# A change to a kernel

A Trainium2 kernel in raw Bass. Each change is traced through the code before it is run; then its result is given, and at the end why.

## The inputs

From the reference program:

~~~python
kernel_name = 'mk_flamingo_gated_d2_seqx_r4_31cd4d'
~~~

The reference program's inputs, by name, type and shape:

~~~text
x: float32 [8, 512, 256]
ctx_1024: float32 [8, 64, 256]
fside_BxSxS2_0: float32 [8, 512, 64]
mask_BxS_ff1: float32 [8, 512]
mask_BxS2_ik0: int32 [8, 64]
g_xattn: float32 [2]
g_ffn: float32 [2]
L0_xattn_Wq: float32 [256, 256]
L0_xattn_bq: float32 [256]
L0_xattn_Wk: float32 [256, 256]
L0_xattn_bk: float32 [256]
L0_xattn_Wv: float32 [256, 256]
L0_xattn_bv: float32 [256]
L0_xattn_beta_risk: float32 []
L0_xattn_beta_prio: float32 []
L0_xattn_beta_impl: float32 []
L0_ffn_Wg_s: float32 [512, 256]
L0_ffn_Wu_s: float32 [512, 256]
L0_ffn_Wd_s: float32 [256, 512]
L0_ffn_Wg: float32 [8, 512, 256]
L0_ffn_Wu: float32 [8, 512, 256]
L0_ffn_Wd: float32 [8, 256, 512]
L0_ffn_Wr: float32 [8, 256]
L0_ffn_rb: float32 [8]
L1_xattn_Ws: float32 [256, 256]
L1_xattn_W: float32 [256, 256]
L1_xattn_w: float32 [256, 1]
L1_xattn_b: float32 [1, 256]
L1_xattn_Wcw: float32 [1, 256]
L1_xattn_bcw: float32 [1]
L1_xattn_Wcb: float32 [1, 256]
L1_xattn_bcb: float32 [1]
L1_ffn_ternary_weight: int32 [256, 256]
L1_ffn_bias: float32 [256]
L1_ffn_act_scale: float32 []
~~~

## The kernel

This version passes the check below. Parts that the changes do not touch are left out, as marked.

~~~python
from contextlib import ExitStack
import concourse.bass as bass
from concourse import mybir
F32 = mybir.dt.float32
BF16 = mybir.dt.bfloat16
I32 = mybir.dt.int32
U32 = mybir.dt.uint32
ALU = mybir.AluOpType
ACT = mybir.ActivationFunctionType
AX = mybir.AxisListType.X
P = 128
LN_EPS = 1e-5
# ... lines 13 to 18 left out
GROUPS = [[0], [1, 2], [3, 4], [5, 6], [7]]
class Lane:
    def __init__(self, sem):
        self.sem, self.count, self.ops, self.seen, self.last = sem, 0, [], {}, None
    def wait(self, *tokens):
        for sem, value in tokens:
            if self.seen.get(sem.name, 0) < value:
                self.seen[sem.name] = value
                self.ops.append(lambda e, s=sem, v=value: e.wait_ge(s, v))
    def do(self, instruction, *after):
        self.wait(*after)
        self.count += 1
        self.ops.append(lambda e: instruction(e).then_inc(self.sem, 1))
        self.last = (self.sem, self.count)
        return self.last
    def then(self, instruction, *after):
        return self.do(instruction, self.last, *after)
    def quiet(self, instruction):
        self.ops.append(instruction)
    def dma(self, transfer, gate, *after):
        self.wait(*after)
        gate.count += 16
        self.ops.append(lambda e: transfer(e).then_inc(gate.sem, 16))
        return (gate.sem, gate.count)
class Gate:
    def __init__(self, sem):
        self.sem, self.count = sem, 0
# ... lines 46 to 53 stand in the diff
        return tokens
class Ring:
# ... lines 56 to 64 stand in the diff
def build(nc, a):
    B, S, D = a["x"].shape
    T = a["fside"].shape[2]
    E, _, I = a["WgT"].shape
    DC, IC, ST = D // P, I // P, S // P
    BT = B * T
    SCALE = float(D) ** -0.5
    EW = 2 * DC * I + IC * D
    GT = [len(g) * ST for g in GROUPS]
    RT = [2 * n + E - 1 for n in GT]
    NTM, RTM = max(GT), max(RT)
    assert sum(GROUPS, []) == list(range(B)) and D == 2 * P and T == 64 and S == 512 and I == 512
    ctx = ExitStack()
    with ctx:
        def sb(name, shape, dt=F32):
            return ctx.enter_context(nc.sbuf_tensor(name, shape, dt))
        def sem(name):
            return ctx.enter_context(nc.semaphore(name))
        def gate(name):
            return Gate(sem(name))
        expert_w = sb("expert_w", [P, E, EW])
        shared_w = sb("shared_w", [P, EW])
# ... lines 87 to 93 stand in the diff
        actT = Slot(sb("actT", [P, I]))
        rows_in = Ring([Slot(sb(f"rows_in{i}", [P, D]), gate(f"s_rows_in{i}")) for i in range(2)])
        rowsT = Ring([Slot(sb(f"rowsT{i}", [P, D])) for i in range(2)])
        rows_out = Ring([Slot(sb(f"rows_out{i}", [P, D]), gate(f"s_rows_out{i}")) for i in range(2)])
        picked = Ring([Slot(sb(f"picked{i}", [P, D]), gate(f"s_picked{i}")) for i in range(3)])
        score = Slot(sb("score", [P, ST, T]), gate("s_score"))
# ... lines 100 to 103 left out
        values = sb("values", [P, B // 2, D])
# ... lines 105 to 117 left out
        before = sb("before", [P, P])
# ... lines 119 to 128 left out
                      t=sb(f"ln_{k}_t", [P, ST])) for k in ("att", "moe0", "moe1", "mix0", "mix1", "lin")}
        sm = {k: sb(f"sm_{k}", [P, ST]) for k in ("amax", "asum", "rmax", "rsum", "ws", "bs", "A", "B", "t")}
        prob = sb("prob", [P, NTM, E])
        prob2 = sb("prob2", [P, NTM, E])
        hot = [sb(f"hot{k}", [P, NTM, E]) for k in range(2)]
        chosen = sb("chosen", [P, NTM + 1, E])
        posn = sb("posn", [P, NTM + 1, E])
        rt = sb("rt", [P, NTM, E])
        rt2 = sb("rt2", [P, E, E])
        rs = {k: sb(f"rs_{k}", [P, n]) for k, n in
              dict(best=NTM, tiles=E, base=E, pos=NTM, cum=E, eid=RTM).items()}
        cmp_id = sb("cmp_id", [P, RTM, E])
        slot_of = [[sb(f"slot_of{g}{k}", [P, NTM], U32) for k in range(2)] for g in range(2)]
# ... lines 142 to 151 stand in the diff
        at = [0]
        def temp(n, dt=F32):
            v = tail[:, at[0]:at[0] + n]
            at[0] += n
            return v.bitcast(dt) if dt is not F32 else v
        ctxT = temp(DC * BT).rearrange("p (c n) -> p c n", c=DC)
        wk, wv, wq, ws = (temp(DC * D).rearrange("p (c n) -> p c n", c=DC) for _ in range(4))
# ... lines 159 to 161 left out
        tern_i = temp(DC * D, I32).rearrange("p (c n) -> p c n", c=DC)
# ... lines 163 to 171 left out
        GX, GF, BR, ASC, BCW, BCB = 0, 2, 4, 7, 8, 9
# ... lines 173 to 202 left out
        V.wait(gates_ok)
        GX0, GX1, GF0, GF1 = (scal[:, k:k + 1] for k in (GX, GX + 1, GF, GF + 1))
# ... lines 205 to 217 left out
        def bank_for(pe=PE):
            b = misc.next()
            PE.wait(*b.take())
# ... lines 221 to 233 left out
        PE.wait(ctx_in, small_in, ident_ok, ones_ok, prep_ok)
# ... lines 235 to 237 left out
        PE.wait(V.last)
# ... lines 239 to 245 left out
        def late_prologue():
# ... lines 247 to 260 left out
            PE.wait(late_in)
# ... lines 262 to 268 left out
        def norm_stats(k, x, ok, first=0):
            s, st = ln[k], {}
# ... lines 271 to 274 left out
            def aggregate():
                V.wait(V.last)
                for i in range(ST):
                    V.do(lambda e, i=i: e.bn_aggr(s["mv"][:, first + i, :], s["stats"][:, i, :]))
            def power():
                c = V.then(lambda e: e.tensor_scalar(var, s["mv"][:, first:first + ST, 1], LN_EPS, None, ALU.add))
                st["r"] = G.do(lambda e: e.tensor_tensor(r, var, halves[:, :], ALU.pow), c)
            def newton():
                V.do(lambda e: e.tensor_tensor(t, r, r, ALU.mult), st["r"])
                V.then(lambda e: e.tensor_tensor(t, t, var, ALU.mult))
                V.then(lambda e: e.tensor_scalar(t, t, -0.5, 1.5, ALU.mult, ALU.add))
                ok[0] = V.then(lambda e: e.tensor_tensor(r, r, t, ALU.mult))
            return [stats, aggregate, power, newton]
        def normalize(k, x, i, at, stats_ok):
# ... lines 289 to 299 stand in the diff
                    b = bank_for()
                    for n, slot in enumerate(slots):
                        PE.wait(slot.ready)
                        for c in range(DC):
# ... lines 304 to 310 stand in the diff
                    box[:] = [V.last]
# ... lines 312 to 318 stand in the diff
            first = GROUPS[gi].index(b) * ST
            key = f"moe{gi % 2}"
            half = (b % 2) * T
            stats1, stats2, lnT1, lnT2 = [None], [None], [], []
            def load():
                x = xs[b] = stream.next()
                x.ready = SP.dma(lambda e: e.dma_start(x.ap[:, :, :], a["x"][b].rearrange("(i p) d -> p i d", p=P)),
                                 x.gate, *x.take())
                st["side"] = SP.dma(lambda e: e.dma_start(score.ap[:, :, :], a["fside"][b].rearrange("(i p) d -> p i d", p=P)),
                                    score.gate, *score.take())
            def arrived():
                V.wait(xs[b].ready)
                V.do(lambda e: e.tensor_scalar(score.ap[:, :, :], score.ap[:, :, :], side_w, None, ALU.mult), st["side"])
            def scores():
                bk = bank_for()
                PE.wait(*lnT1, *attn_ready)
                for i in range(ST):
# ... lines 336 to 345 stand in the diff
            def softmax():
                sc, m = score.ap, sm["amax"]
                V.then(lambda e: e.tensor_reduce(m[:, :], sc[:, :, :], AX, ALU.max))
# ... lines 349 to 355 stand in the diff
                V.then(lambda e: e.reciprocal(sm["asum"][:, :], sm["asum"][:, :]))
                st["sum"] = V.then(lambda e: e.tensor_scalar(sm["asum"][:, :], sm["asum"][:, :], GX0, None, ALU.mult))
            def turn():
                bk, w = bank_for(), st["w"]
                PE.wait(st["e"])
                for i in range(ST):
                    f = lambda e, i=i: e.transpose(bk.ap[:, i * P:(i + 1) * P], w.ap[:, i * P:(i + 1) * P], ident[:, :])
                    done = PE.do(f) if i == ST - 1 else PE.quiet(f)
                st["eT"] = A.do(lambda e: e.activation(w.ap[:, 512:1024], bk.ap[:, :], ACT.Copy), done)
                bk.free = [st["eT"]]
            def weigh(h):
                def step():
                    bk, w, x = bank_for(), st["w"], xs[b].ap
                    PE.wait(st["eT"])
                    for n in range(2):
                        i = 2 * h + n
                        f = lambda e, i=i, n=n: e.matmul(bk.ap[:, n * D:(n + 1) * D], w.ap[half:half + T, 512 + i * P:512 + (i + 1) * P],
                                                         values[half:half + T, b // 2, :], start=True, stop=True)
                        done = PE.do(f) if n else PE.quiet(f)
                    if h == 1:
                        w.free = [done]
                    for n in range(2):
                        i = 2 * h + n
                        V.do(lambda e, i=i, n=n: e.scalar_tensor_tensor(
                            out=x[:, i, :], in0=bk.ap[:, n * D:(n + 1) * D], scalar=sm["asum"][:, i:i + 1], in1=x[:, i, :],
                            op0=ALU.mult, op1=ALU.add), done, st["sum"])
                    bk.free = [V.last]
# ... lines 383 to 392 stand in the diff
                    PE.quiet(lambda e, o=o: e.matmul(o, ones[0:1, :], row_rb[0:1, :], start=True, stop=False))
                    for c in range(DC):
# ... lines 395 to 401 stand in the diff
                st["p"] = A.last
            def sigmoid():
                pr = prob[:, first:first + ST, :]
# ... lines 405 to 413 stand in the diff
            pr, p2, ch, rb = prob[:, 0:n, :], prob2[:, 0:n, :], chosen[:, 0:n, :], rt[:, 0:n, :]
            best = rs["best"][:, 0:n]
            def wide_(v):
                return v.unsqueeze(2).to_broadcast([P, n, E])
            def choose(k):
                rank = rank8[:, :].unsqueeze(1).to_broadcast([P, n, E])
                def step():
                    src, top, h = (pr, p2)[k], share[par][k][:, 0:n], hot[k][:, 0:n, :]
                    V.then(lambda e, s=src, t=top: e.tensor_reduce(t, s, AX, ALU.max))
                    V.then(lambda e, s=src, t=top: e.tensor_tensor(rb, s, wide_(t), ALU.is_equal))
                    V.then(lambda e: e.tensor_tensor(rb, rb, rank, ALU.mult))
                    V.then(lambda e: e.tensor_reduce(best, rb, AX, ALU.max))
                    V.then(lambda e, h=h: e.tensor_tensor(h, rank, wide_(best), ALU.is_equal))
                    if k == 0:
                        V.then(lambda e, h=h: e.scalar_tensor_tensor(out=p2, in0=h, scalar=-2.0, in1=pr, op0=ALU.mult, op1=ALU.add))
                return step
            def choice():
# ... lines 431 to 435 left out
            def count():
                bk = bank_for()
                PE.wait(V.last, consts_ok)
# ... lines 439 to 446 left out
            def place():
                total = posn[:, n, :]
                t2 = rt2[:, :, :]
                tiles, base, cum = (rs[k][:, :] for k in ("tiles", "base", "cum"))
# ... lines 451 to 457 left out
            def place_rows():
                pos, base = posn[:, 0:n, :], rs["base"][:, :]
                V.then(lambda e: e.tensor_tensor(pos, pos, base.unsqueeze(1).to_broadcast([P, n, E]), ALU.add))
                for k in range(2):
                    V.then(lambda e, k=k: e.tensor_tensor(rb, hot[k][:, 0:n, :], pos, ALU.mult))
                    V.then(lambda e: e.tensor_reduce(rs["pos"][:, 0:n], rb, AX, ALU.add))
                    V.then(lambda e, k=k: e.tensor_copy(slot_of[par][k][:, 0:n], rs["pos"][:, 0:n]), *gathers_done[par])
            def place_owners():
                cum = rs["cum"][:, :]
                cm = cmp_id[:, 0:R, :]
                V.then(lambda e: e.tensor_tensor(cm, cum.unsqueeze(1).to_broadcast([P, R, E]),
                                                 tile_id[:, 0:R].unsqueeze(2).to_broadcast([P, R, E]), ALU.is_le))
# ... lines 470 to 556 stand in the diff
            bg, bu = w["banks"]
            h = w["act"] = act.next()
            t = A.do(lambda e: e.activation(h.ap[:, :], bg.ap[:, :], ACT.Tanh, scale=0.5), w["gate_ok"], *h.take())
            V.do(lambda e: e.scalar_tensor_tensor(out=h.ap[:, :], in0=h.ap[:, :], scalar=1.0, in1=bg.ap[:, :],
                                                  op0=ALU.add, op1=ALU.mult), t)
            w["h"] = V.then(lambda e: e.scalar_tensor_tensor(out=h.ap[:, :], in0=h.ap[:, :], scalar=0.5, in1=bu.ap[:, :],
# ... lines 563 to 568 stand in the diff
            for c in range(IC):
# ... lines 570 to 639 stand in the diff
            stats, lnT = [None], mixT[b]
            waiting = []
            def gather(i, k):
                def step():
                    y = picked.next()
                    y.ready = G.dma(lambda e: e.indirect_dma_start(
                        out=y.ap[:, :], out_offset=None, in_=outs_dram[par][0:RT[gi] * P, :],
                        in_offset=bass.IndirectOffsetOnAxis(ap=slot_of[par][k][:, first + i:first + i + 1], axis=0)),
                        y.gate, *stored[gi].values(), *y.take())
                    waiting.append((i, k, y))
                return step
            def add():
                i, k, y = waiting.pop(0)
# ... lines 653 to 657 left out
            ahead = len(picked.slots)
            steps = order[:ahead]
            for g in order[ahead:]:
                steps += [add, g]
            steps += [add] * ahead + [lambda: V.wait(V.last)]
# ... lines 663 to 669 left out
        def feature(b, ec):
            def step():
                bk = bank_for()
                PE.wait(*mixT[b])
                for c in range(DC):
                    f = lambda e, c=c: e.matmul(bk.ap[:, :], feat_w[:, c, ec * P:(ec + 1) * P], out_work.ap[:, c * S:(c + 1) * S],
                                                start=c == 0, stop=c == DC - 1)
                    done = PE.do(f) if c == DC - 1 else PE.quiet(f)
                if ec == DC - 1:
                    out_work.free = [done]
                feat_ok[b, ec] = V.do(lambda e: e.tensor_copy(featT[ec].ap[:, :], bk.ap[:, :]), done, *feat_read[ec])
                bk.free = [feat_ok[b, ec]]
# ... lines 682 to 685 left out
        def sum_unit(u):
            b, ec, m, w, ready = u
            PE.wait(ready)
            if (ec, m) == (0, 0):
                PE.wait(*rho_bank.take())
# ... lines 691 to 697 left out
        def tanh_steps(b, ec):
            def unit(m):
                def step():
# ... lines 701 to 703 left out
                    for n in range(2):
                        t = b * T + 2 * m + n
                        z, f, c = w.ap[:, n * S:(n + 1) * S], featT[ec].ap[:, :], txtT[:, ec, t:t + 1]
                        if on_scalar:
                            ready = A.do(lambda e, z=z, f=f, c=c: e.activation(z, f, ACT.Tanh, bias=c), feat_ok[b, ec], *free)
# ... lines 709 to 712 left out
                    else:
                        ready = A.do(lambda e: e.activation(w.ap[:, :], w.ap[:, :], ACT.Tanh), V.last)
# ... lines 715 to 718 left out
            steps = [unit(m) for m in range(T // 2)]
# ... lines 720 to 725 left out
        def mix_out(b):
            st = {}
# ... lines 728 to 732 left out
            def turn():
                w, bk = st["w"], bank_for()
                PE.wait(st["ev"])
# ... lines 736 to 753 left out
            def weigh_with(out, vec):
                def step():
                    cv = vec[:, b * T:(b + 1) * T].unsqueeze(1).to_broadcast([P, ST, T])
                    V.then(lambda e: e.tensor_tensor(rho[:, :, :], rho_e[:, :, :], cv, ALU.mult))
                    V.then(lambda e: e.tensor_reduce(sm[out][:, :], rho[:, :, :], AX, ALU.add))
                    V.then(lambda e: e.tensor_tensor(sm[out][:, :], sm[out][:, :], sm["rsum"][:, :], ALU.mult))
# ... lines 760 to 772 left out
            def apply_to_x():
                V.wait(V.last)
                for i in range(ST):
                    V.do(lambda e, i=i: e.tensor_scalar(x.ap[:, i, :], x.ap[:, i, :], sm["A"][:, i:i + 1], sm["B"][:, i:i + 1],
                                                        ALU.mult, ALU.add))
                V.wait(V.last)
            def quantize(i):
                def step():
                    s, o = normalize("lin", x.ap, i, i, stats4[0]), normed.next()
                    q = out_work.ap[:, S:2 * S].bitcast(BF16)[:, i * D:(i + 1) * D]
                    V.then(lambda e: e.tensor_scalar(o.ap[:, :], s.ap[:, :], inv_step, 0.0, ALU.mult, ALU.max), *o.take())
                    V.do(lambda e: e.tensor_scalar(s.ap[:, :], s.ap[:, :], inv_step, 0.0, ALU.mult, ALU.min))
# ... lines 785 to 791 stand in the diff
                pb, q = bk.ap[:, :].bitcast(BF16), w.ap[:, S:2 * S].bitcast(BF16)
                PE.wait(V.last)
                for n in range(ST * DC):
                    f = lambda e, n=n: e.transpose(pb[:, n * P:(n + 1) * P], q[:, n * P:(n + 1) * P], identb[:, :])
                    done = PE.do(f) if n == ST * DC - 1 else PE.quiet(f)
                st["qT"] = V.do(lambda e: e.tensor_copy(w.ap[:, 0:S].bitcast(BF16), pb), done)
                bk.free = [st["qT"]]
            def linear(h):
                def step():
                    w, bk = out_work, bank_for()
                    qT = w.ap[:, 0:S].bitcast(BF16)
                    PE.wait(st["qT"])
# ... lines 804 to 817 left out
                    if h == 1:
                        slot = xs[b]
# ... lines 820 to 825 left out
        def mix(gi):
            g = GROUPS[gi]
            steps = mix_in(g[0]) + [feature(g[0], 0), feature(g[0], 1)]
            for n, b in enumerate(g):
                out = unfinished[:]
                steps += out[:1] + merge(tanh_steps(b, 0), out[1:])
                a1 = tanh_steps(b, 1)
                flush = a1.pop()
                more = []
                if n + 1 < len(g):
                    a1 = merge(a1, mix_in(g[n + 1]) + [feature(g[n + 1], 0)])
                    more = [feature(g[n + 1], 1)]
                steps += a1 + [flush] + more
                unfinished[:] = mix_out(b)
            return steps
        late_prologue()
        temps_read = [PE.last, V.last]
        experts_in = [None]
        def load_weights():
            load_expert(shared_w[:, :], a["WgsT"], a["WusT"], a["WdsT"])
            zero_rows(rows_dram[0])
            for k in range(E):
                load_expert(expert_w[:, k, :], a["WgT"][k], a["WuT"][k], a["WdT"][k], *(temps_read if k >= E - 2 else []))
            zero_rows(rows_dram[1])
            experts_in[0] = g_exp.token()
# ... lines 851 to 874 stand in the diff
        block = ctx.enter_context(nc.Block())
        for name, lane in (("sync", SP), ("gpsimd", G), ("scalar", A), ("vector", V), ("tensor", PE)):
            def body(e, lane=lane):
                for op in lane.ops:
                    op(e)
            {"sync": block.sync, "gpsimd": block.gpsimd, "scalar": block.scalar, "vector": block.vector,
             "tensor": block.tensor}[name](body)
class _Later:
    def __init__(self, xs, b):
        self.xs, self.b = xs, b
    @property
    def ap(self):
        return self.xs[self.b].ap
    def __getitem__(self, key):
        return self.xs[self.b].ap[key]
def kernel(**inputs):
# ... lines 891 to 894 left out
    B, T = i["ctx_1024"].shape[0], i["ctx_1024"].shape[1]
    D = i["x"].shape[2]
# ... lines 897 to 924 left out
~~~

## The check

Each version is built for the chip and then run in the instruction-level simulator with its race detector on. The run must end, and the outputs must be finite and agree with the reference within bounds. A version can fail by a data race, a semaphore race, a deadlock, NaN or inf, wrong values, a read of memory that it has not written, or a refusal by the build. The simulator fills memory that was never written with NaN and refuses most reads of bytes that still belong to an earlier tile.

## Change 1, to the kernel above

~~~diff
--- before.py
+++ after.py
@@ -46,8 +46,8 @@
     def token(self):
         return (self.sem, self.count)
 class Slot:
-    def __init__(self, ap, gate=None):
-        self.ap, self.gate, self.free, self.ready = ap, gate, [], None
+    def __init__(self, ap, gate=None, pool_gate=None):
+        self.ap, self.gate, self.pool_gate, self.free, self.ready = ap, gate, pool_gate, [], None
     def take(self):
         assert self.free is not None, "taken before its last user gave it back"
         tokens, self.free = self.free, None
@@ -56,9 +56,12 @@
     def __init__(self, slots):
         self.slots, self.at = slots, -1
     def next(self):
-        self.at += 1
-        slot = self.slots[self.at % len(self.slots)]
-        return slot
+        for _ in self.slots:
+            self.at += 1
+            slot = self.slots[self.at % len(self.slots)]
+            if slot.free is not None:
+                return slot
+        assert False, "all slots are held"
 def merge(*lists):
     keyed = [((i + 0.5) / len(l), n, i, s) for n, l in enumerate(lists) for i, s in enumerate(l)]
     return [s for _, _, _, s in sorted(keyed, key=lambda k: k[:3])]
@@ -87,7 +90,7 @@
         stream = Ring([Slot(sb(f"x{i}", [P, ST, D]), gate(f"s_x{i}")) for i in range(6)])
         normT = Slot(sb("normT", [P, DC * S]))
         featT = [Slot(sb(f"featT{c}", [P, S])) for c in range(DC)]
-        normed = Ring([Slot(sb(f"normed{i}", [P, D]), gate(f"s_normed{i}")) for i in range(4)])
+        normed = Ring([Slot(sb(f"normed{i}", [P, D]), gate(f"s_normed{i}"), gate(f"s_scatter{i}")) for i in range(4)])
         wide = Ring([Slot(sb(f"wide{i}", [P, 1024])) for i in range(4)])
         attn_work, out_work = Slot(sb("attn_work", [P, 1024])), Slot(sb("out_work", [P, 1024]))
         act = Ring([Slot(sb(f"act{i}", [P, I])) for i in range(2)])
@@ -142,10 +145,11 @@
         share = [[sb(f"share{g}{k}", [P, NTM]) for k in range(2)] for g in range(2)]
         owner = [sb(f"owner{g}", [P, RTM], I32) for g in range(2)]
         banks = [Slot(ctx.enter_context(nc.psum_tensor(f"bank{i}", [P, 512], F32))) for i in range(8)]
-        up_banks = Ring([(banks[0], banks[1]), (banks[2], banks[3])])
+        up_banks = [(banks[0], banks[1]), (banks[2], banks[3])]
         actT_bank, row_bank, rho_bank = banks[4], banks[5], banks[6]
         misc = Ring([banks[7], banks[0], banks[1], banks[2], banks[3], banks[4], banks[5]])
         rows_dram = [nc.dram_tensor(f"rows_by_expert{g}", (RTM * P, D), F32, kind="Internal").ap() for g in range(2)]
+        norm_dram = nc.dram_tensor("norm_rows", (NTM, P, D), F32, kind="Internal").ap()
         outs_dram = [nc.dram_tensor(f"expert_rows{g}", (RTM * P, D), F32, kind="Internal").ap() for g in range(2)]
         V, A, PE, G, SP = (Lane(sem(n)) for n in ("s_vector", "s_scalar", "s_tensor", "s_gpsimd", "s_sync"))
         tail = expert_w[:, E - 2:E, :].rearrange("p e n -> p (e n)")
@@ -289,11 +293,11 @@
             s, slot = ln[k], normed.next()
             slot.ready = V.do(lambda e: e.tensor_scalar(slot.ap[:, :], x[:, i, :], s["mv"][:, at, 0:1], s["r"][:, at:at + 1],
                                                         ALU.subtract, ALU.mult), stats_ok, *slot.take())
-            slot.free = []
+            slot.free = [slot.ready]
             return slot
         def chunks(slot):
             return slot.ap[:, :].rearrange("p (c n) -> p c n", c=DC)
-        def transpose_norm(k, x, first, stats_ok, box, target):
+        def transpose_norm(k, x, first, stats_ok, box, target, keep=None):
             def pair(h):
                 def step():
                     slots = [normalize(k, x, i, first + i, stats_ok[0]) for i in (2 * h, 2 * h + 1)]
@@ -304,7 +308,7 @@
                             f = lambda e, n=n, c=c, s=slot: e.transpose(b.ap[:, (n * DC + c) * P:(n * DC + c + 1) * P],
                                                                         s.ap[:, c * P:(c + 1) * P], ident[:, :])
                             done = PE.do(f) if c == DC - 1 else PE.quiet(f)
-                        slot.free = [done]
+                        slot.free = [done] + ([keep(2 * h + n, slot)] if keep else [])
                     out = chunks(target).rearrange("p c (i n) -> p i c n", n=P)[:, 2 * h:2 * h + 2, :, :]
                     b.free = [V.do(lambda e: e.tensor_copy(out, b.ap[:, :].rearrange("p (i c n) -> p i c n", i=2, c=DC)),
                                    done, *(target.take() if h == 0 else []))]
@@ -312,7 +316,8 @@
                 return step
             return [pair(0), pair(1)]
         xs = {}
-        moe_ok = {}
+        normT_ok = {}
+        kept, norm_read = {}, {}
         def attend(b):
             st = {}
             gi = next(i for i, g in enumerate(GROUPS) if b in g)
@@ -336,10 +341,10 @@
                     o = bk.ap[:, i * T:(i + 1) * T]
                     PE.quiet(lambda e, o=o: e.matmul(o, ones[0:1, :], row_qb[0:1, b * T:(b + 1) * T], start=True, stop=False))
                     for c in range(DC):
-                        f = lambda e, o=o, c=c, i=i: e.matmul(o, normT.ap[:, c * S + i * P:c * S + (i + 1) * P],
+                        f = lambda e, o=o, c=c, i=i: e.matmul(o, attn_work.ap[:, c * S + i * P:c * S + (i + 1) * P],
                                                               keysq[:, c, b * T:(b + 1) * T], start=False, stop=c == DC - 1)
                         done = PE.do(f) if c == DC - 1 and i == ST - 1 else PE.quiet(f)
-                normT.free = [done]
+                st["scored"] = done
                 sc = score.ap
                 bk.free = [V.do(lambda e: e.scalar_tensor_tensor(out=sc[:, :, :], in0=bk.ap[:, 0:ST * T].rearrange("p (i t) -> p i t", t=T),
                                                                  scalar=SCALE, in1=sc[:, :, :], op0=ALU.mult, op1=ALU.add), V.last, done)]
@@ -349,7 +354,7 @@
                 V.then(lambda e: e.tensor_tensor(sc[:, :, :], sc[:, :, :], m[:, :].unsqueeze(2).to_broadcast([P, ST, T]), ALU.subtract))
                 w = st["w"] = attn_work
                 ex = st["ex"] = w.ap[:, 0:ST * P].rearrange("p (i t) -> p i t", t=P)[:, :, half:half + T]
-                st["e"] = A.do(lambda e: e.activation(ex, sc[:, :, :], ACT.Exp), V.last, *w.take())
+                st["e"] = A.do(lambda e: e.activation(ex, sc[:, :, :], ACT.Exp), V.last, st["scored"])
                 score.free = [st["e"]]
             def sums():
                 V.do(lambda e: e.tensor_reduce(sm["asum"][:, :], st["ex"], AX, ALU.add), st["e"])
@@ -383,10 +388,14 @@
                 return step
             def attended():
                 V.wait(V.last)
-            def normed_moe():
-                moe_ok[b] = stats2[0]
+            def keep(i, slot):
+                tok = SP.dma(lambda e: e.dma_start(norm_dram[first + i], slot.ap[:, :]), slot.gate, slot.ready,
+                             *norm_read.get(first + i, []))
+                kept[first + i] = tok
+                return tok
             def logits():
                 bk = bank_for()
+                normT_ok[b] = lnT2
                 PE.wait(*lnT2)
                 for i in range(ST):
                     o = bk.ap[:, i * E:(i + 1) * E]
@@ -395,7 +404,6 @@
                         f = lambda e, o=o, c=c, i=i: e.matmul(o, normT.ap[:, c * S + i * P:c * S + (i + 1) * P], router_w[:, c, :],
                                                               start=False, stop=c == DC - 1)
                         done = PE.do(f) if c == DC - 1 and i == ST - 1 else PE.quiet(f)
-                normT.free = [done]
                 pr = prob[:, first:first + ST, :]
                 bk.free = [A.do(lambda e: e.activation(pr, bk.ap[:, 0:ST * E].rearrange("p (i n) -> p i n", n=E), ACT.Exp, scale=-1.0),
                                 done, *prob_free)]
@@ -405,9 +413,9 @@
                 V.do(lambda e: e.tensor_scalar(pr, pr, 1.0, None, ALU.add), st["p"])
                 V.then(lambda e: e.reciprocal(pr, pr))
             x = _Later(xs, b)
-            return ([load, arrived] + norm_stats("att", x, stats1) + transpose_norm("att", x, 0, stats1, lnT1, normT)
+            return ([load, arrived] + norm_stats("att", x, stats1) + transpose_norm("att", x, 0, stats1, lnT1, attn_work)
                     + [scores, softmax, sums, turn, weigh(0), weigh(1), attended] + norm_stats(key, x, stats2, first)
-                    + [normed_moe] + transpose_norm(key, x, first, stats2, lnT2, normT) + [logits, sigmoid])
+                    + transpose_norm(key, x, first, stats2, lnT2, normT, keep) + [logits, sigmoid])
         prob_free = []
         def route(gi):
             par, n, R, group = gi % 2, GT[gi], RT[gi], GROUPS[gi]
@@ -470,87 +478,104 @@
                 V.then(lambda e: e.tensor_reduce(rs["eid"][:, 0:R], cm, AX, ALU.add))
                 placed[gi] = V.then(lambda e: e.tensor_scalar(owner[par][:, 0:R], rs["eid"][:, 0:R], float(E - 1), None, ALU.min),
                                     *owner_free[par])
+            rows = {}
+            def reload(i):
+                def step():
+                    slot = rows[i] = normed.next()
+                    slot.ready = SP.dma(lambda e: e.dma_start(slot.ap[:, :], norm_dram[i]), slot.gate, kept[i], *slot.take())
+                    norm_read[i] = [slot.ready]
+                return step
             def scatter(i):
                 def step():
-                    b, key = group[i // ST], f"moe{par}"
-                    slot = normalize(key, xs[b].ap, i % ST, i, moe_ok[b])
+                    slot = rows[i]
                     for k in range(2):
                         tok = G.dma(lambda e, k=k: e.indirect_dma_start(
                             out=rows_dram[par], out_offset=bass.IndirectOffsetOnAxis(ap=slot_of[par][k][:, i:i + 1], axis=0),
-                            in_=slot.ap[:, :], in_offset=None), slot.gate, slot.ready, placed[gi], *rows_free[par],
+                            in_=slot.ap[:, :], in_offset=None), slot.pool_gate, slot.ready, placed[gi], *rows_free[par],
                             g_zero.token())
-                    slot.free = [tok]
-                    scattered.setdefault(gi, {})[slot.gate.sem.name] = tok
+                    slot.free = [tok, slot.ready]
+                    scattered.setdefault(gi, {})[slot.pool_gate.sem.name] = tok
                 return step
-            return [choose(0), choose(1), choice, count, place, place_rows, place_owners] + [scatter(i) for i in range(n)]
+            moves = [s for i in range(n + 2) for s in ([scatter(i - 2)] if i > 1 else []) + ([reload(i)] if i < n else [])]
+            return [choose(0), choose(1), choice, count, place, place_rows, place_owners] + moves
         placed, scattered = {}, {}
         gathers_done = [[], []]
         owner_free = [[], []]
         rows_free = [[], []]
-        tiles = [(gi, "shared", i) for gi in range(len(GROUPS)) for i in range(GT[gi])]
-        tiles = []
-        for gi in range(len(GROUPS)):
-            tiles += [(gi, "shared", i) for i in range(GT[gi])] + [(gi, "routed", s) for s in range(RT[gi])]
+        units = []
         work = {}
         stored = {}
+        HALF = S // 2
+        def shared_units(b):
+            return [("shared", b, h, k) for h in range(2) for k in range(2)]
+        def routed_units(gi):
+            return [("routed", gi, s, None) for s in range(RT[gi])]
+        def is_routed(n):
+            return n < len(units) and units[n][0] == "routed"
         def fetch(n):
-            if n >= len(tiles) or tiles[n][1] != "routed":
+            if not is_routed(n) or "rows" in work.get(n, {}):
                 return
-            gi, _, s = tiles[n]
+            _, gi, s, _ = units[n]
             r = work.setdefault(n, {})["rows"] = rows_in.next()
             r.ready = SP.dma(lambda e: e.dma_start(r.ap[:, :], rows_dram[gi % 2][s * P:(s + 1) * P, :]), r.gate,
                              *r.take(), *scattered[gi].values())
         def turn_rows(n):
-            if n >= len(tiles):
+            if not is_routed(n) or "rowsT" in work.get(n, {}):
                 return
-            gi, kind, s = tiles[n]
-            w = work.setdefault(n, {})
-            if kind == "routed":
-                r = w["rows"]
-                w["owner_ok"] = placed[gi]
-            else:
-                b = GROUPS[gi][s // ST]
-                r = normalize(f"moe{gi % 2}", xs[b].ap, s % ST, s, moe_ok[b])
+            fetch(n)
+            _, gi, s, _ = units[n]
+            w = work[n]
+            r = w["rows"]
             PE.wait(r.ready, *row_bank.take())
             for c in range(DC):
                 f = lambda e, c=c: e.transpose(row_bank.ap[:, c * P:(c + 1) * P], r.ap[:, c * P:(c + 1) * P], ident[:, :])
                 done = PE.do(f) if c == DC - 1 else PE.quiet(f)
-            r.free = [done]
-            if kind == "routed":
-                rows_free[gi % 2] = [done]
-            w["rows_ok"] = done
-        def copy_rows(n):
-            if n >= len(tiles):
-                return
-            w = work[n]
+            r.free = rows_free[gi % 2] = [done]
             t = w["lhsT"] = rowsT.next()
-            w["rowsT"] = V.do(lambda e: e.tensor_copy(t.ap[:, :], row_bank.ap[:, 0:D]), w["rows_ok"], *t.take())
+            w["rowsT"] = V.do(lambda e: e.tensor_copy(t.ap[:, :], row_bank.ap[:, 0:D]), done, *t.take())
             row_bank.free = [w["rowsT"]]
         N1 = DC * I
         def gate_products(n):
-            gi, kind, s = tiles[n]
-            w = work[n]
-            w["banks"] = up_banks.next()
-            PE.wait(w["rowsT"], experts_in[0])
+            kind, gi, s, _ = units[n]
+            w = work.setdefault(n, {})
+            w["banks"] = up_banks[n % 2]
+            PE.wait(experts_in[0])
             if kind == "routed":
-                PE.wait(w["owner_ok"])
+                PE.wait(w["rowsT"], placed[gi])
                 def load_owner(e):
                     w["e"] = e.value_load(owner[gi % 2][0:1, s:s + 1], min_val=0, max_val=E - 1)
                 PE.quiet(load_owner)
-            weights = expert_w[:, :, :].rearrange("p e n -> p (e n)")
-            w["rhs"] = lambda lo, m: (shared_w[:, lo:lo + m] if kind == "shared"
-                                      else weights[:, bass.ds(w["e"] * EW + lo, m)])
-            w["gate_ok"] = products(w, w["banks"][0], 0)
+            else:
+                PE.wait(*normT_ok[gi])
+            w["gate_ok"] = products(n, w["banks"][0], 0)
         def up_products(n):
+            kind, b, h, k = units[n]
             w = work[n]
-            w["up_ok"] = products(w, w["banks"][1], N1)
-            w["lhsT"].free = [w["up_ok"]]
-        def products(w, bank, lo):
+            w["up_ok"] = products(n, w["banks"][1], N1)
+            if kind == "routed":
+                w["lhsT"].free = [w["up_ok"]]
+            elif (h, k) == (1, 1):
+                normT.free = [w["up_ok"]]
+        def expert_rows(w, lo, n):
+            return expert_w[:, :, :].rearrange("p e n -> p (e n)")[:, bass.ds(w["e"] * EW + lo, n)]
+        def products(n, bank, lo):
+            kind, _, h, k = units[n]
+            w = work[n]
             PE.wait(*bank.take())
-            t = w["lhsT"].ap
-            for c in range(DC):
-                f = lambda e, c=c: e.matmul(bank.ap[:, :], t[:, c * P:(c + 1) * P], w["rhs"](lo + c * I, I), start=c == 0, stop=c == DC - 1)
-                done = PE.do(f) if c == DC - 1 else PE.quiet(f)
+            if kind == "routed":
+                t = w["lhsT"].ap
+                for c in range(DC):
+                    f = lambda e, c=c: e.matmul(bank.ap[:, :], t[:, c * P:(c + 1) * P], expert_rows(w, lo + c * I, I),
+                                                start=c == 0, stop=c == DC - 1)
+                    done = PE.do(f) if c == DC - 1 else PE.quiet(f)
+            else:
+                for j in range(2):
+                    for c in range(DC):
+                        at = lo + c * I + (2 * k + j) * P
+                        f = lambda e, c=c, j=j, at=at: e.matmul(bank.ap[:, j * HALF:(j + 1) * HALF], shared_w[:, at:at + P],
+                                                                normT.ap[:, c * S + h * HALF:c * S + (h + 1) * HALF],
+                                                                start=c == 0, stop=c == DC - 1)
+                        done = PE.do(f) if (j, c) == (1, DC - 1) else PE.quiet(f)
             return done
         def gate_act(n):
             w = work[n]
@@ -563,6 +588,8 @@
                                                              op0=ALU.mult, op1=ALU.mult), w["up_ok"])
             bg.free = bu.free = [w["h"]]
         def turn_act(n):
+            if not is_routed(n):
+                return
             w = work[n]
             h = w["act"]
             PE.wait(w["h"], *actT_bank.take())
@@ -570,70 +597,66 @@
                 f = lambda e, c=c: e.transpose(actT_bank.ap[:, c * P:(c + 1) * P], h.ap[:, c * P:(c + 1) * P], ident[:, :])
                 done = PE.do(f) if c == IC - 1 else PE.quiet(f)
             h.free = [done]
-            w["turned"] = done
-        def copy_act(n):
-            w = work[n]
-            w["actT"] = A.do(lambda e: e.activation(actT.ap[:, :], actT_bank.ap[:, :], ACT.Copy), w["turned"], *actT.take())
+            w["actT"] = A.do(lambda e: e.activation(actT.ap[:, :], actT_bank.ap[:, :], ACT.Copy), done, *actT.take())
             actT_bank.free = [w["actT"]]
         def narrow(n):
-            gi, kind, s = tiles[n]
-            w = work[n]
+            kind, gi, s, k = units[n]
+            w = work.pop(n)
+            if kind == "shared":
+                b, h, bank = gi, s, actT_bank
+                PE.wait(w["h"], *(bank.take() if k == 0 else []))
+                for i in range(2):
+                    for j in range(2):
+                        at = 2 * N1 + (2 * k + j) * D
+                        f = lambda e, i=i, j=j, at=at: e.matmul(bank.ap[:, i * D:(i + 1) * D],
+                                                                w["act"].ap[:, j * HALF + i * P:j * HALF + (i + 1) * P],
+                                                                shared_w[:, at:at + D], start=(k, i, j) == (0, 0, 0), stop=(k, i, j) == (1, 1, 1))
+                        done = PE.do(f) if (i, j) == (1, 1) else PE.quiet(f)
+                w["act"].free = [done]
+                if k == 1:
+                    x = xs[b].ap[:, 2 * h:2 * h + 2, :]
+                    bank.free = [V.do(lambda e: e.scalar_tensor_tensor(out=x, in0=bank.ap[:, :].rearrange("p (i d) -> p i d", d=D),
+                                                                       scalar=GF0, in1=x, op0=ALU.mult, op1=ALU.add), done)]
+                return
             PE.wait(w["actT"], *row_bank.take())
             for c in range(IC):
                 f = lambda e, c=c: e.matmul(row_bank.ap[:, 0:D], actT.ap[:, c * P:(c + 1) * P],
-                                            w["rhs"](2 * N1 + c * D, D), start=c == 0, stop=c == IC - 1)
+                                            expert_rows(w, 2 * N1 + c * D, D), start=c == 0, stop=c == IC - 1)
                 done = PE.do(f) if c == IC - 1 else PE.quiet(f)
             actT.free = [done]
-            w["done"] = done
-            if kind == "routed" and s == RT[gi] - 1:
+            if s == RT[gi] - 1:
                 owner_free[gi % 2] = [done]
-        def add_or_store(n):
-            gi, kind, s = tiles[n]
-            done = work.pop(n)["done"]
-            if kind == "shared":
-                x = xs[GROUPS[gi][s // ST]].ap[:, s % ST, :]
-                row_bank.free = [V.do(lambda e: e.scalar_tensor_tensor(out=x, in0=row_bank.ap[:, 0:D], scalar=GF0, in1=x,
-                                                                       op0=ALU.mult, op1=ALU.add), done)]
-            else:
-                y = rows_out.next()
-                row_bank.free = [V.do(lambda e: e.tensor_copy(y.ap[:, :], row_bank.ap[:, 0:D]), done, *y.take())]
-                tok = SP.dma(lambda e: e.dma_start(outs_dram[gi % 2][s * P:(s + 1) * P, :], y.ap[:, :]), y.gate,
-                             row_bank.free[0], *gathers_done[gi % 2])
-                y.free = [tok]
-                stored.setdefault(gi, {})[y.gate.sem.name] = tok
-        def expert_steps(gi):
-            lo = sum(GT[:gi]) + sum(RT[:gi])
-            hi = lo + GT[gi] + RT[gi]
-            last = hi == len(tiles)
-            steps = []
-            for n in range(lo, hi + last):
-                def gate_step(n=n):
-                    if n == lo and n not in work:
-                        turn_rows(n)
-                        copy_rows(n)
-                    if n < len(tiles):
-                        gate_products(n)
-                def turn_step(n=n):
-                    if n - 1 in work:
-                        turn_act(n - 1)
-                        copy_act(n - 1)
-                    if n + 1 < hi:
-                        turn_rows(n + 1)
-                        copy_rows(n + 1)
-                    for m in ([n + 3] if n > lo else [n + 1, n + 2, n + 3]):
-                        if m < hi:
-                            fetch(m)
-                def up_step(n=n):
-                    if n < len(tiles):
-                        up_products(n)
-                def down_step(n=n):
-                    if n - 1 in work:
-                        narrow(n - 1)
-                        add_or_store(n - 1)
-                    if n < len(tiles):
-                        gate_act(n)
-                steps += [gate_step, turn_step, up_step, down_step]
-            return steps
+            y = rows_out.next()
+            row_bank.free = [V.do(lambda e: e.tensor_copy(y.ap[:, :], row_bank.ap[:, 0:D]), done, *y.take())]
+            tok = SP.dma(lambda e: e.dma_start(outs_dram[gi % 2][s * P:(s + 1) * P, :], y.ap[:, :]), y.gate,
+                         row_bank.free[0], *gathers_done[gi % 2])
+            y.free = [tok]
+            stored.setdefault(gi, {})[y.gate.sem.name] = tok
+        def expert_steps(more, drain=False):
+            lo = len(units)
+            units.extend(more)
+            hi = lo + len(more)
+            def gate_step(n):
+                turn_rows(n)
+                if n < hi:
+                    gate_products(n)
+            def turn_step(n):
+                if n - 1 in work:
+                    turn_act(n - 1)
+                if n + 1 < hi:
+                    turn_rows(n + 1)
+                for m in ([n + 3] if n > lo else [n + 1, n + 2, n + 3]):
+                    if m < hi:
+                        fetch(m)
+            def up_step(n):
+                if n < hi:
+                    up_products(n)
+            def down_step(n):
+                if n - 1 in work:
+                    narrow(n - 1)
+                if n < hi:
+                    gate_act(n)
+            return [lambda n=n, f=f: f(n) for n in range(lo, hi + drain) for f in (gate_step, turn_step, up_step, down_step)]
         def mix_in(b):
             gi = next(i for i, g in enumerate(GROUPS) if b in g)
             first, par = GROUPS[gi].index(b) * ST, gi % 2
@@ -785,7 +808,7 @@
                     V.then(lambda e: e.tensor_tensor(s.ap[:, :], s.ap[:, :], o.ap[:, :], ALU.add))
                     V.then(lambda e: e.tensor_scalar(s.ap[:, :], s.ap[:, :], QMAX, -QMAX, ALU.min, ALU.max))
                     V.then(lambda e: e.tensor_scalar(q, s.ap[:, :], ROUND, ROUND, ALU.add, ALU.subtract), *(out_work.take() if i == 0 else []))
-                    s.free, o.free = [], []
+                    s.free = o.free = [V.last]
                 return step
             def turn_quant():
                 w, bk = out_work, bank_for()
@@ -851,24 +874,36 @@
         def run(steps):
             for s in steps:
                 s()
-        def attends(gi):
-            return [s for b in GROUPS[gi] for s in attend(b)] + route(gi)
         NG = len(GROUPS)
-        first = attends(0)
-        run(first[:1])
+        ahead = attend(0)
+        run(ahead[:1])
         load_weights()
-        run(first[1:])
+        run(ahead[1:])
         misc.slots, misc.at = [banks[7]], 0
+        for b in GROUPS[0][1:]:
+            run(merge(expert_steps(shared_units(b - 1)), attend(b)))
+        run(merge(expert_steps(shared_units(GROUPS[0][-1])), route(0)))
         for gi in range(NG):
-            tile_steps = expert_steps(gi)
-            run(tile_steps[:4])
-            beside = [tile_steps[4:]]
-            if gi + 1 < NG:
-                beside.append(attends(gi + 1))
-            if gi:
-                beside.append(mix(gi - 1))
-            run(merge(*beside))
-        misc.slots = [banks[i] for i in (7, 0, 1, 2, 3, 4, 5)]
+            routed = routed_units(gi)
+            after = GROUPS[gi + 1] if gi + 1 < NG else []
+            side = mix(gi - 1) if gi else []
+            parts = max(len(after), 1)
+            for k in range(parts):
+                if k:
+                    more = shared_units(after[k - 1])
+                else:
+                    more = shared_units(GROUPS[gi][-1]) if gi else []
+                n = -(-len(routed) // (parts - k))
+                more, routed = more + routed[:n], routed[n:]
+                m = -(-len(side) // (parts - k))
+                beside, side = side[:m], side[m:]
+                other = attend(after[k]) if after else []
+                if other and k == parts - 1:
+                    other = other + route(gi + 1)
+                pipe = expert_steps(more, gi == NG - 1)
+                run(pipe[:4])
+                run(merge(*[l for l in (pipe[4:], other, beside) if l]))
+        misc.slots, misc.at = [banks[i] for i in (7, 0, 1, 2, 3, 4, 5)], -1
         on_scalar_too[0] = False
         run(mix(NG - 1) + unfinished)
         SP.wait(*[t for x in stream.slots for t in x.free])
~~~

### Trace

1. The diff, hunk by hunk.
- `Slot` gains `pool_gate`; `Ring.next` skips slots with `free is None` and asserts if all are held.
- `normed` gets four semaphores `s_scatter{i}`; `up_banks` becomes a list over banks 0 to 3; `norm_dram` (NTM, P, D) is added.
- `normalize` leaves `[slot.ready]`; `transpose_norm` takes `keep`, which stores each normalized tile to `norm_dram`.
- `attend`: the first transposed norm goes to `attn_work`; `normT` holds only the second one.
- `route`: `reload(i)` reads `norm_dram[i]` into a `normed` slot and `scatter` uses `pool_gate`.
- Expert work: units per group; shared units read `normT` directly, sum in `actT_bank` and add to x; routed units keep the old path.
- `quantize` leaves `[V.last]`; the driver loop interleaves units, attends and mixes in parts.

2. `attn_work` reuse. The pair at h == 0 takes it; 1024 columns equal DC*S = 1024, both F32. `scores` waits `*lnT1`, then reads all of it. `softmax` writes `ex` over columns `half:half+T` of each 128 block, after `V.last, st["scored"]`, so after the PE reads. Does the old 64-column half spoil `turn`? It holds finite normalized values, transposed into the other 64 partitions; `weigh` reads only `w.ap[half:half+T, ...]`. The release is in `weigh(1)`, `w.free = [done]`, and the next V copy waits on it. The PE transposes and the ScalarE copy lie before that PE token; the V reduction in `sums` is covered by later `V.then` waits.

3. `normT` lifetime. It is taken by attend step 19 of 23 and released by `up_products` at (h, k) == (1, 1). Could a take come first in issue order and trip the assert? Batch 0: all four shared units run beside `route(0)`, before `attend(1)`. gi=0, k=1: `shared_units(1)` leads the pipe; its fourth up step is index 10 of `pipe[4:]`. With E = 8, for illustration, RT = 15 splits into 8 and 7, so the pipe has 11 units and 40 remaining steps: key 10.5/40 = 0.26. The take in `attend(2)+route(1)` (23+7+16 = 46) has key 19.5/46 = 0.42. gi=1, k=0 gives about 0.18 against 19.5/23 = 0.85. gi=3: about 0.10 against 19.5/38 = 0.51. The release is always issued first, and its PE token follows the logits reads on the same in-order engine.

4. Shared arithmetic. Gate: stationary `shared_w[:, at:at+P]`, moving `normT` of 256 tokens, output 128 hidden rows by 256 tokens, at bank columns j*256. The j=1 `start` clears the whole bank's bits, but j=0 is already complete, and clearing leaves data. Activation keeps that layout. Down: stationary `act[:, j*HALF+i*P ...]` has K = hidden chunk 2k+j and M = 128 tokens; moving is `shared_w` at `2*N1+(2k+j)*D`. Output i*D belongs to token tile 2h+i, matching `x[:, 2h:2h+2]`.

5. Is a single `start` at (k,i,j) == (0,0,0) enough for both column halves? The Trainium skill's PSUM page says the first flagged matmul clears the bits over the whole 2 KiB bank, and an unflagged one overwrites where the bit is clear. So (0,1,0) overwrites and the other six add. Nothing else may touch bank 4 between k=0 and k=1: `turn_act` returns for units that are not routed, `misc.slots` is `[banks[7]]`, and the bank stays taken until k == 1. The next h waits for V's add.

6. `keep` and `reload`. `keep` waits `slot.ready` and the previous `norm_read`; its token joins `slot.free`, so the next V write or SP reload waits for the store. `reload(i)` waits `kept[i]` and `slot.take()`. Each `slot.gate` has one transfer in flight, because the next user waits on the earlier token before the slot is refilled. `pool_gate` takes two scatters, +32, and only the full value is waited for through the last token. All `norm_dram` rows of a group are read by `route` before the next group's `keep`, and `norm_read` orders the rewrite. NTM = 8 covers first+i up to 7.

7. Can `normed` run out? `moves` gives reload 0, reload 1, scatter 0, reload 2 and so on, so at most two are held. A mix pair or `quantize` needs two more, and `next` advances past the one just used to the other unheld slot. `quantize` now leaves `V.last`, which a later reload by SP waits for. No assert.

8. Other rings. `rows_in` (2): at n = lo, `turn_rows(lo+1)` fetches and frees, then lo+2 and lo+3 are held; at lo+1, lo+2 is freed before lo+4 is fetched. At a part's end every fetched row below `hi` was turned. `rowsT`: n held, n+1 taken, n released by `up_products`. `act`: n-1 is released by `turn_act` or `narrow` before `gate_act(n)`. x slots: before `attend(6)`, `mix_out(0)` has run in the first half of `mix(1)`; before `attend(7)` batches 2 to 6 are held, so one remains.

9. Pipeline across parts. The last unit is narrowed in `run(pipe[:4])` of the next part, so `stored[gi]` is complete before `mix(gi)` issues gathers; the last group uses `drain`. `scattered[gi]` is complete, since `route(gi)` finishes before that group's routed units. Each batch's shared add is issued before its mix: 2 in loop 1, 4 in loop 2, 6 in loop 3, 7 in loop 4.

10. Overwriting `share` and `slot_of`. `route(3)` in gi=2, k=1 starts `choose` at 23.5/46 = 0.51 of that half and `place_rows` at 0.62. `mix_in(2)` sits before the second batch's tanh steps, about 0.2 into the half by a rough count (some step lists are left out). `route(4)` writes columns 0 to 3 only, which batch 3 reads early; batch 4 uses 4 to 7.

11. Waiting cycles. Every token is made when its operation is issued, and every lane replays issue order, so waits point backwards only. The late bound `w["e"]` is set by `load_owner` on PE before its uses; `work.pop` leaves the captured dictionary intact. SP blocking on `keep` only delays later transfers.

12. WAR on x: shared adds by V wait for PE matmuls, which waited `normT_ok`, after the V normalization. RAW: `attended` waits `V.last`. `rows_dram` reuse: `rows_free` holds a PE token after every fetch of gi-2. Legality: new operands are SBUF and PSUM on PE and V, and DMA touches only SBUF and DRAM. SBUF does not grow.

13. Weighing: no fault found. The riskiest new access is the unflagged accumulation of two column halves in `actT_bank`, closed by `start=(k, i, j) == (0, 0, 0)` and `bank.take() if k == 0`. The next riskiest is `attn_work`, closed by `st["scored"]`. Residual doubt lies in left-out mix lines. The forecast is a pass.

Verdict before the run: it passes the check (chance of passing: 83 in 100).

### Result

The version passed the check.

## Why change 1 passed

A near version failed with a data race:

~~~text
RaceCondition: Single-core race (core 0)
WRITE(normed2) without proper synchronization with prior op WRITE(normed2) that updates s_normed2 to 256, but this WRITE only waited on s_normed2 >= 240. The prior op is SDMA packets on HWDGE queue of SP (qSPDynamicHW) engines 0,1,2,3,4,5,6,7,8,9,10,11,12,13,14,15 (#281 on engine 0).
Prior Instruction I-622 :  SP DMACopy wait:S[s_normed0]>=240 out=[dt.float32@normed2_set:[[256, 128], [1, 256]]] in=[dt.float32@norm_rows_set:[[256, 128], [1, 256]]] queue=qSPDynamicHW mode=Copy oob_is_err=True cce_op=AluOpType.bypass single_packet=False ant_dge_precooked=True  update:S[s_normed2]+=16
[cut]
~~~

From that version to this one:

~~~diff
--- before.py
+++ after.py
@@ -294,5 +294,5 @@
             slot.ready = V.do(lambda e: e.tensor_scalar(slot.ap[:, :], x[:, i, :], s["mv"][:, at, 0:1], s["r"][:, at:at + 1],
                                                         ALU.subtract, ALU.mult), stats_ok, *slot.take())
-            slot.free = []
+            slot.free = [slot.ready]
             return slot
         def chunks(slot):
@@ -494,5 +494,5 @@
                             in_=slot.ap[:, :], in_offset=None), slot.pool_gate, slot.ready, placed[gi], *rows_free[par],
                             g_zero.token())
-                    slot.free = [tok]
+                    slot.free = [tok, slot.ready]
                     scattered.setdefault(gi, {})[slot.pool_gate.sem.name] = tok
                 return step
@@ -809,5 +809,5 @@
                     V.then(lambda e: e.tensor_scalar(s.ap[:, :], s.ap[:, :], QMAX, -QMAX, ALU.min, ALU.max))
                     V.then(lambda e: e.tensor_scalar(q, s.ap[:, :], ROUND, ROUND, ALU.add, ALU.subtract), *(out_work.take() if i == 0 else []))
-                    s.free, o.free = [], []
+                    s.free = o.free = [V.last]
                 return step
             def turn_quant():
~~~

The most fragile place is the reuse of a `normed` slot. Before the change only the vector engine wrote these slots. So `s.free, o.free = [], []` was safe: the next writer was on V, behind `V.then` waits. Now `reload` makes an SP DMA a second writer.

The new writer must learn from `slot.free` that both the earlier load and the last V access are done. In this version `quantize` leaves `s.free = o.free = [V.last]`. That V token lies behind `slot.take()`, and so behind the earlier scatter and reload. `scatter` leaves `[tok, slot.ready]`, which names the reload's own `s_normed` count.

In the near version those lists were `[]` and `[tok]`. The report names an earlier DMA from `norm_rows` into `normed2` that raises `s_normed2` to 256, and a later write of `normed2` that had waited only for 240. The later instruction is cut. Likely it is a reload after `quantize`, which gets no token from the slot's list.

The deciding rule is the message's: a rewrite must be synchronized with the prior DMA's write. For an SP reload, the Trainium skill's DMA page agrees that one queue does not order a later DMA after an earlier DMA's write and that the full completion increment is what orders them. Each changed line alone was not run.

On a chip. No chip run of this version is shown, and a pass in the simulator leaves that open.

The trace in hindsight. The forecast was right. Steps 6 and 7 decided it. Step 7 quotes the `V.last` that SP now waits for. Step 6 asserts that "the next user waits on the earlier token" without citing `slot.free = [tok, slot.ready]`, the line that names the reload's count.

Step 3's "attend step 19 of 23" holds only when counted from 0, as its "index 10" is: `target.take()` runs in `pair(0)`, the 20th of 23 steps; its key 19.5/46 is right.

Step 10's place for `mix_in(2)` is a rough guess over left-out step lists, and step 8's return of x slots rests on left-out lines. The pass settles both for the check as run.

To carry over. When a DMA becomes a second writer of buffers that one engine used to rewrite, check that every path returning a slot leaves tokens that lie behind both the last engine access and the last DMA into it; an empty list that was safe with one writer no longer is.
